# A change to a kernel

A Trainium2 kernel in raw Bass. Each change is traced through the code before it is run; then its result is given, and at the end why.

## The inputs

From the reference program:

~~~python
kernel_name = 'mk_gnn_preln_d2_gnn_r8_f81a59'
~~~

The reference program's inputs, by name, type and shape:

~~~text
x: float32 [6250, 256]
src: int32 [100000]
dst: int32 [100000]
edge_attr_256: float32 [100000, 256]
L0_gnn_u: float32 [64, 256]
L0_gnn_Wq: float32 [256, 256]
L0_gnn_bq: float32 [256]
L0_gnn_Wk: float32 [256, 256]
L0_gnn_bk: float32 [256]
L0_gnn_Wv: float32 [256, 256]
L0_gnn_bv: float32 [256]
L0_gnn_Wo: float32 [256, 256]
L0_gnn_bo: float32 [256]
L0_gnn_W1: float32 [256, 768]
L0_gnn_b1: float32 [256]
L0_gnn_W2: float32 [256, 256]
L0_gnn_b2: float32 [256]
L1_gnn_W1: float32 [256, 256]
L1_gnn_b1: float32 [256]
L1_gnn_Wn: float32 [512, 256]
L1_gnn_bn: float32 [256]
L1_gnn_w_param: float32 [256]
L1_gnn_b_param: float32 [256]
~~~

## The kernel

This version passes the check below. Parts that the changes do not touch are left out, as marked.

~~~python
import itertools
from contextlib import ExitStack
import concourse.bass as bass
from concourse import mybir
F32, F16 = mybir.dt.float32, mybir.dt.float16
I32, I16 = mybir.dt.int32, mybir.dt.int16
ALU = mybir.AluOpType
ACT = mybir.ActivationFunctionType
AX = mybir.AxisListType.X
P = 128
N, E, D = 6250, 100000, 256
HEADS = 8
# ... lines 13 to 19 left out
NWS = -(-N // SW)
GROUPS = 5
SPREAD = 1
G1 = GROUPS - SPREAD
SORTS = G1 + GROUPS
EG = E // GROUPS
KP = 125
COLS = EG // KP
TILES = -(-EG // P)
TAILS = NWS - 1
JT = TILES + TAILS
JW = -(-JT // 4) * 4
LOADS = 8
NLOC = 160
BOTH = NLOC + TILES
TREST = TILES - P
TURN = 512 - P
RING = 64
SLOTS, TB = 5, 4
BEATS = -(-TILES // TB)
OHS = 12
QUAD = 4
SEGS = 7
WSEG = NWS // SEGS
BATCH = 4
BATCHES = COLS // BATCH
COLUMN_OPS = 4
COUNT_ATOM = SEGS
CC_ATOM = COUNT_ATOM + 3
PLACE_ATOM = CC_ATOM + 5
PRE_ATOM = PLACE_ATOM + 13
PW = 3
PRES = -(-NWS // PW)
TREE_ATOM = PRE_ATOM + PRES
SPLIT_ATOM = TREE_ATOM + 8
RANK_ATOMS = SPLIT_ATOM + 4
FINAL_ATOM = RANK_ATOMS + BATCHES * COLUMN_OPS + 5
TURN_ATOM = FINAL_ATOM + 5
BIAS_ATOM = FINAL_ATOM + 9
# ... lines 59 to 64 stand in the diff
EPS = 1e-5
FMAX = 3.4028234663852886e38
EB = 4
EB = 4
EBLK = EB * P
EBLKS = -(-SPREAD * EG // EBLK)
ELAST = (SPREAD * EG - (EBLKS - 1) * EBLK) // EB
EARLY = 16
ETILES = EB * EBLKS
COPIES = 4
AROWS = NBLK * P
FSLOTS = 4
PIECES = 8
FILLS = (4, 7, 7, 7)
PIECE = AROWS // P * D // PIECES
ESLOTS = 4
MSLOTS = 6
QSLOTS = 3
XLOADS = 16 * CBODIES
FIRST = 13
WBLOCK = 6
CSTEP = (EBLKS - FIRST) // (NW + 2)
KEY0 = 1024
assert NWS % SEGS == 0 and NW % CHB == 0 and COLS % BATCH == 0 and BOTH <= 512 and RING & (RING - 1) == 0 and NWS * SW >= N
assert (SPREAD * EG) % EB == 0 and EBLKS <= P and EARLY % 2 == 0 and ETILES % COPIES == 0 and N + P < AROWS and CSTEP >= 1 and 2 * FIRST >= NW
TAIL = N - (NBLK - 2) * P
VECS = ["bq", "bk", "bv", "bo", "b1", "lb1", "wp", "bp"]
class Chain:
    def __init__(self, eng, sem, base=0):
        self.eng, self.sem, self.base, self.n = eng, sem, base, 0
    def mark(self, ins):
        self.n += 1
        ins.then_inc(self.sem, 1)
    def sync(self):
        self.eng.wait_ge(self.sem, self.base + self.n)
# ... lines 100 to 105 stand in the diff
        def sb(name, shape, dt=F32):
            return ctx.enter_context(nc.sbuf_tensor(name, shape, dt))
        def sem(name):
            return ctx.enter_context(nc.semaphore(name))
        y0_dram = nc.dram_tensor("y0_scratch", (NW, P, CH), F32).ap()
        aggc_dram = [nc.dram_tensor(f"agg_copy{r}", (AROWS, D), F32).ap() for r in range(COPIES)]
        pre_dram = nc.dram_tensor("pre_scratch", (NW, P, CH), F32).ap()
        ht_dram = nc.dram_tensor("ht_scratch", (NW, P, CH), F32).ap()
        brow_dram = nc.dram_tensor("column_starts", (2, NWS * COLS), F16).ap()
        g_dram = nc.dram_tensor("g_table", (NBLK * P, D), F32).ap()
        g_chunks = g_dram.rearrange("(c j p) f -> c p j f", p=P, j=2)
        agg = sb("agg", [P, NW * CH])
        store = sb("store", [P, (NW + 2 * CHB) * CH])
        oh = sb("oh", [P, CHB * CH])
        dist = sb("dist", [P, 2 * CH])
        msk = sb("msk", [P, NWS * COLS], F16)
        cum = sb("cum", [P, NWS * COLS], F16)
        hits = sb("hits", [P, BATCH * P], F16)
        win = sb("win", [P, SORTS * COLS], F16)
        v1 = sb("v1", [P, SORTS * COLS], F16)
        v2 = sb("v2", [P, SORTS * COLS], F16)
        rtab = sb("rtab", [P, COLS], F16)
        ttab = sb("ttab", [P, COLS], F16)
        idx_all = sb("idx_all", [P, 2 * TILES], I32)
        nloc_all = sb("nloc_all", [P, 2 * JT])
# ... lines 131 to 136 stand in the diff
        sbias = sb("sbias", [P, 2, HEADS])
        dec_a = sb("dec_a", [P, 2 * P], I32)
        dec_b = sb("dec_b", [P, 2], I32)
        dec_c = sb("dec_c", [P, COLS], I32)
        place = sb("place", [P, COLS], I32)
        w1bT = sb("w1bT", [P, KD * D])
        w2T = sb("w2T", [P, KD * D])
        lw1 = sb("lw1", [P, KD, D])
        wn = sb("wn", [P, 2 * KD, D])
        b2bc = sb("b2bc", [P, D])
        bnbc = sb("bnbc", [P, D])
        ident = sb("ident", [P, P])
        tri = sb("tri", [P, P])
        ones = sb("ones", [P, P])
        zr = sb("zr", [P, BOTH], F16)
        iota1 = sb("iota1", [P, SW])
        iota2 = sb("iota2", [P, JT, 2], F16)
# ... lines 154 to 157 left out
        toti = sb("toti", [P, NWS], I32)
# ... lines 159 to 193 left out
        tmov = spare[:, 0:2 * BATCH * TILES].rearrange("p (b n) -> p b n", b=2)
        after = RING * D + BATCH * TILES
        jobtile = store[:, after:after + JT]
        pick = store[:, after + JT:after + 3 * JT].rearrange("p (a n) -> p a n", a=2)
        turned = store[:, after + 3 * JT:after + 3 * JT + 2 * P].rearrange("p (a n) -> p a n", a=2)
        node16 = hits[:, 0:TILES]
        node16i = node16.bitcast(I16)
        nodes = hits[:, NLOC:NLOC + 2 * TILES].bitcast(F32)
# ... lines 202 to 212 left out
        keys = msk[:, 0:4 * GROUPS * COLS].bitcast(I32)
        sort_keys = keys[:, SPREAD * COLS:2 * GROUPS * COLS]
        rows0 = msk[:, 4 * GROUPS * COLS:4 * GROUPS * COLS + 2 * G1 * COLS].bitcast(I32)
        part_a = cum[:, 0:2 * SORTS * COLS].bitcast(I32)
# ... lines 217 to 224 left out
        at = [0]
# ... lines 226 to 231 left out
        scol, dcol, skey, seen, firsts = (area(ETILES).rearrange("p (j b) -> p j b", j=EB) for _ in range(5))
        idx1 = area(ETILES).rearrange("p (b j) -> p b j", j=EB).bitcast(I32)
# ... lines 234 to 236 left out
        raw_src, src_rows = area(EBLK).bitcast(I32), area(EBLK)
# ... lines 238 to 242 left out
        def wTk(t, k):
            return t[:, k * D:(k + 1) * D]
        def vec(name, k):
            c = 2 * VECS.index(name) + k
            return vcol[:, c:c + 1]
        s_keys, s_w, s_w3, s_vec = (sem(n) for n in ("s_keys", "s_w", "s_w3", "s_vec"))
        s_gi, s_p = sem("s_gpconst"), sem("s_vprologue")
        s_wt, s_wtc, s_we = sem("s_wt"), sem("s_wtc"), sem("s_we")
        s_attv, s_attp = sem("s_attention_vector"), sem("s_attention_tensor")
        VC, K8, QKC, YC, MC = range(1, 6)
        VT, QK, Y, M = range(1, 5)
        s_sort, s_cnt, s_pre, s_w2, s_offr = (sem(n) for n in ("s_sort", "s_cnt", "s_pre", "s_w2", "s_offr"))
        s_mask, s_cc, s_start, s_startd, s_startl = (sem(n) for n in
                                                     ("s_mask", "s_colcount", "s_colstart", "s_startstore", "s_startload"))
        s_pf, s_pfd = sem("s_prefix"), sem("s_placed")
        s_col, s_colmm, s_scat, s_dec = (sem(n) for n in ("s_col", "s_colmm", "s_scat", "s_dec"))
        s_hit, s_code, s_lag = sem("s_hit"), sem("s_code"), sem("s_lag")
# ... lines 260 to 265 stand in the diff
        s_h, s_tp, s_hT, s_sc, s_scv = (sem(n) for n in ("s_h", "s_tp", "s_hT", "s_sc", "s_scv"))
        s_d, s_e, s_po, s_w9, s_a1, s_pv = (sem(n) for n in ("s_d", "s_e", "s_po", "s_w9", "s_a1", "s_pv"))
        s_z, s_z2 = sem("s_aggzero"), sem("s_aggzero2")
        s_zt, s_src, s_rows, s_srct, s_scol = (sem(n) for n in ("s_zerotile", "s_src", "s_srcrows", "s_srctr", "s_scol"))
        s_zf = [sem(f"s_copyzero{r}") for r in range(COPIES)]
        s_el = [sem(f"s_edges{q}") for q in range(ESLOTS)]
        s_sr, s_same, s_first, s_ix, s_m1, s_mg = (sem(n) for n in
                                                  ("s_srow", "s_same", "s_first", "s_index", "s_sum1", "s_merged"))
        s_sa = [sem(f"s_scatter{r}") for r in range(COPIES)]
        s_fc = s_el
        s_fa, s_ft, s_fe = sem("s_foldadd"), sem("s_foldtr"), sem("s_foldout")
        s_wg, s_wtr = sem("s_weight"), sem("s_weighttr")
        s_xl = [sem(f"s_xl{q}") for q in range(CHB)]
        s_xb, s_p1, s_t1, s_r, s_p2, s_x1, s_bn = (sem(n) for n in
                                                  ("s_xb", "s_p1", "s_t1", "s_r", "s_p2", "s_x1", "s_bn"))
        s_yl = [sem(f"s_yl{q}") for q in range(CHB)]
        s_ys = [sem(f"s_ys{q}") for q in range(CHB)]
# ... lines 283 to 299 left out
            if a < RANK_ATOMS:
                return 0.6 if TREE_ATOM <= a < SPLIT_ATOM else 0.35
            if a < FINAL_ATOM - 5:
                return 0.42
            return 0.3
        WORK = list(itertools.accumulate((job_weight(a) for a in range(ATOMS)), initial=0.0))
        def spread_over(budgets):
            total = list(itertools.accumulate(budgets))
            cuts = [0] + [sum(w <= WORK[-1] * c / total[-1] + 1e-6 for w in WORK) - 1 for c in total]
            return [range(a, b) for a, b in zip(cuts, cuts[1:])]
        HEADED = spread_over([0.95 if t < TAILS else 1.37 for t in range(LAST_STEP)])
        PLAIN = spread_over([1.0] * LAST_STEP)
        BLOCKS = spread_over([1.0] * (WBLOCK + 1) + [2.0] * (FIRST - WBLOCK - 1) + [0.76] * (EBLKS - 2 - FIRST)) + [range(0)] * 2
        HEADED += [range(0)] * (TILES - LAST_STEP)
        PLAIN += [range(0)] * (TILES - LAST_STEP)
        STAGES = (range(0, G1), range(G1, SORTS))
        def steps(stage):
# ... lines 317 to 329 stand in the diff
        NTH = {job: n for n, job in enumerate(ORDER)}
        JOBS1 = G1 * JT
        def atoms_at(stage, g, t):
            if g not in STAGES[stage] or g + 1 >= SORTS:
                return range(0)
            return (PLAIN if g == STAGES[stage][0] else HEADED)[t]
        def beat_of(g, t):
# ... lines 337 to 342 stand in the diff
            stop = next(n for n in range(p + 1, JT + 1) if n in (TILES, JT) or n % LOADS == 0)
            return slice(g % 2 * JW + p, g % 2 * JW + stop)
        def table(g, n, width):
            at = g % 2 * width + n
            return slice(at, at + 1)
        def copy_of(t):
            return t % 2 if t < EARLY else t % COPIES
        def nth_on_copy(t):
            return sum(copy_of(i) == copy_of(t) for i in range(t))
        def loads_before(q):
            return 16 * len(range(q, EBLKS, ESLOTS))
        def rows_of(b):
            return P if b + 1 < EBLKS else ELAST
        def chunk_of(b):
            return (b - FIRST) // CSTEP if b >= FIRST and (b - FIRST) % CSTEP == 0 and (b - FIRST) // CSTEP < NW else None
        def after_chunk(b):
            return chunk_of(b - 1) if b else None
# ... lines 360 to 362 left out
        def _(sp):
# ... lines 364 to 373 left out
            for n, key in enumerate(("src", "dst")):
# ... lines 375 to 378 left out
            for n, name in enumerate(VECS):
# ... lines 380 to 412 left out
            for b in range(EBLKS):
# ... lines 414 to 416 left out
                    if n < NW:
                        x_stat(n)
                if b + ESLOTS < EBLKS:
                    edge_load(b + ESLOTS)
                if b == FIRST - 1:
                    for n in range(CHB):
                        x_norm(n)
                elif chunk_of(b) is not None and chunk_of(b) + CHB < NW:
                    x_norm(chunk_of(b) + CHB)
                if chunk_of(b) is not None and chunk_of(b) >= 2:
                    pre_store(chunk_of(b) - 2)
            for n in range(NW - 2, NW):
                pre_store(n)
            sp.wait_ge(s_z, 1)
            for r in range(COPIES):
                for n in range(sum(FILLS[:r]), sum(FILLS[:r + 1])):
                    sp.dma_start(agg[:, n * CH:(n + 1) * CH].rearrange("p (j f) -> p j f", j=2),
# ... lines 434 to 439 stand in the diff
            def x_chunk(n):
                q = n % CHB
                if n >= CHB:
                    sp.wait_ge(s_x1, n - CHB + 1)
                sp.dma_start(pre[:, n * CH:(n + 1) * CH], pre_dram[n]).then_inc(s_yl[q], 16)
                x_rows(n)
            for n in range(NW):
                x_chunk(n)
            def y0_store(n):
                sp.wait_ge(s_y0, n + 1)
                sp.dma_start(y0_dram[n], agg[:, n * CH:(n + 1) * CH]).then_inc(s_ys[n % CHB], 16)
            def ht_store(n):
                sp.wait_ge(s_ht, n + 1)
                sp.dma_start(ht_dram[n], pre[:, n * CH:(n + 1) * CH]).then_inc(s_hs, 16)
            def g_store(n):
                sp.wait_ge(s_gc, n + 1)
                sp.dma_start(g_chunks[n], slot2k(ring, CHB + n % CHB).rearrange("p (j f) -> p j f", j=2)).then_inc(s_gs[n % CHB], 16)
            for n in range(NW + 3):
                if n < NW:
                    y0_store(n)
                if 1 <= n <= NW:
                    ht_store(n - 1)
                if n >= 3:
# ... lines 463 to 468 stand in the diff
                if n < LASTS:
                    sp.wait_ge(s_fy, n + 1)
                else:
                    sp.wait_ge(s_fy2, n - LASTS + 1)
                at = pre[:, n * CH:(n + 1) * CH].rearrange("p (j f) -> p j f", j=2)
                if n == NW - 1:
                    sp.dma_start(out[N - TAIL:N, :], at[0:TAIL, 0, :]).then_inc(s_fs, 16)
                else:
                    sp.dma_start(out[n * WIN:(n + 1) * WIN, :].rearrange("(j p) f -> p j f", p=P), at).then_inc(s_fs, 16)
            for n in range(NW):
                q = n % CHB
                sp.wait_ge(s_bm, n + 1)
                sp.dma_start(slot2k(ring, CHB + q), ht_dram[n]).then_inc(s_xl[q], 16)
                sp.dma_start(pre[:, n * CH:(n + 1) * CH], y0_dram[n]).then_inc(s_fl[n // CHB], 16)
                if n >= 2 * CHB + 4:
                    result(n - 2 * CHB - 4)
            for n in range(NW - 2 * CHB - 4, NW):
# ... lines 486 to 488 left out
        def _(gp):
            gp.memset(zeros, 0.0).then_inc(s_zt, 1)
            gp.iota(rows0[0:KP, :], pattern=[[0, G1], [1, COLS]], base=0, channel_multiplier=COLS).then_inc(s_gi, 1)
            gp.iota(dec_a[:, :], pattern=[[1, 2 * P]], base=0, channel_multiplier=0).then_inc(s_gi, 1)
            gp.iota(dec_b[:, 0:2], pattern=[[P, 2]], base=0, channel_multiplier=1).then_inc(s_gi, 1)
            gp.memset(ones[:, :], 1.0).then_inc(s_gi, 1)
            gp.memset(zr[:, :], 0.0).then_inc(s_gi, 1)
            gp.wait_ge(s_gi, 5)
            gp.affine_select(out=tri[:, :], in_=ones[:, :], compare_op=ALU.is_gt, fill=0.0, base=0,
                             pattern=[[1, P]], channel_multiplier=-1).then_inc(s_gi, 1)
            gp.affine_select(out=ident[:, :], in_=ones[:, :], compare_op=ALU.is_equal, fill=0.0, base=0,
                             pattern=[[1, P]], channel_multiplier=-1).then_inc(s_gi, 1)
            gp.memset(pick16[:, :], 0.0).then_inc(s_gi, 1)
            gp.wait_ge(s_gi, 8)
            gp.memset(pick16[:, NWS - 1:NWS], 1.0).then_inc(s_gi, 1)
            gp.affine_select(out=tri16[:, :], in_=tri[:, :], compare_op=ALU.is_gt, fill=1.0, base=KP,
                             pattern=[[0, P]], channel_multiplier=-1).then_inc(s_gi, 1)
            for t in range(ETILES):
                b, j, r = t // EB, t % EB, copy_of(t)
                if j == 0:
                    gp.wait_ge(s_ix, b + 1)
                if j % 2 == 0:
                    gp.wait_ge(s_mg, t // 2 + 1)
                if nth_on_copy(t) == 0:
                    gp.wait_ge(s_zf[r], 16)
                else:
                    gp.wait_ge(s_sa[r], 16 * nth_on_copy(t))
                gp.indirect_dma_start(out=aggc_dram[r][:, :], out_offset=bass.IndirectOffsetOnAxis(ap=idx1[:, b, j:j + 1], axis=0),
                                      in_=merged[:, t // 2 % MSLOTS, (t % 2) * D:(t % 2 + 1) * D], in_offset=None,
                                      compute_op=ALU.add).then_inc(s_sa[r], 16)
            for r in range(COPIES):
                gp.wait_ge(s_sa[r], 16 * sum(copy_of(t) == r for t in range(ETILES)))
            gp.sem_inc(s_z, 1)
            gp.wait_ge(s_a1, 2 + NW)
            gp.wait_ge(s_ps, 16 * NW)
            def fold_piece(to, by, n):
                into, off = (aggc_dram[r].rearrange("(p c) f -> p (c f)", p=P)[:, n * PIECE:(n + 1) * PIECE] for r in (to, by))
                gp.dma_start(into, off, accum_op=ALU.add).then_inc(s_fa, 16)
            def gathers(table_dram, g):
                gp.wait_ge(s_dec, g + 1)
                stage = 0 if g < G1 else 1
                for t in range(TILES):
                    at, done = g * TILES + t, 0
                    old_g, old_t = divmod(at - RING, TILES)
                    if at >= RING and old_g in STAGES[stage]:
# ... lines 534 to 540 stand in the diff
                                          in_offset=bass.IndirectOffsetOnAxis(ap=idx_all[:, table(g, t, TILES)], axis=0)
                                          ).then_inc(s_g[beat_of(g, t) % SLOTS], 16)
                    n = t // 8
                    if t % 8 == 7 and g < 2 and n < PIECES:
                        if g and n == 0:
                            gp.wait_ge(s_fa, 16 * PIECES)
                        fold_piece(1, 2 + g, n)
            for g in range(G1):
                gathers(a["edge_attr"], g)
            def clear(n):
                gp.wait_ge(s_ys[n % CHB], 16 * (n // CHB) + 16)
                gp.memset(agg[:, n * CH:(n + 1) * CH], 0.0).then_inc(s_z2, 1)
            for n in range(NW):
                gp.wait_ge(s_h2, n + 1)
                at = agg[:, n * CH:(n + 1) * CH]
                gp.tensor_tensor(at, at, slot2k(ring, n % CHB), ALU.add).then_inc(s_y0, 1)
                if n >= 4:
# ... lines 558 to 560 left out
            for q in range(CHB):
                gp.wait_ge(s_gs[q], 16 * CBODIES)
            gp.wait_ge(s_hs, 16 * NW)
            for g in range(G1, SORTS):
                gathers(g_dram[:, :], g)
            for n in range(LASTS):
                if n % CHB == 0:
                    gp.wait_ge(s_fl[n // CHB], 16 * CHB)
                    gp.wait_ge(s_nr, n // CHB + 1)
                for j in range(2):
                    at = agg[:, n * CH + j * D:n * CH + (j + 1) * D]
                    r = gp.tensor_scalar(at, at, rstd[:, 2 * n + j:2 * n + j + 1], 0.0, ALU.mult, ALU.max)
                r.then_inc(s_o, 1)
                gp.wait_ge(s_o, n + 1)
                at = pre[:, n * CH:(n + 1) * CH]
                gp.tensor_tensor(at, at, agg[:, n * CH:(n + 1) * CH], ALU.add).then_inc(s_fy, 1)
        @block.scalar
        def _(act):
# ... lines 579 to 592 left out
            def weights_ready():
                for n, (dst, src) in enumerate(((w1aT, pt[0]), (w1bT, pt[2]), (w1cT, pt[3]), (w2T, pt[2]), (woT, pt[0]))):
# ... lines 595 to 597 left out
                act.activation(wexp[:, :], vcol[:, 2 * VECS.index("wp"):2 * VECS.index("wp") + 2], ACT.Exp).then_inc(s_we, 1)
# ... lines 599 to 627 left out
            for b in range(EBLKS):
                n, last = chunk_of(b), after_chunk(b)
# ... lines 630 to 637 left out
                if last is not None:
                    act.wait_ge(s_d, last + 1)
                    act.activation(soft[:, 1, last % 2, :], soft[:, 0, last % 2, :], ACT.Exp).then_inc(s_e, 1)
# ... lines 641 to 650 left out
                elif chunk_of(b - CSTEP) == NW - 1:
                    weights_out(NW - 1)
                    pre_out(NW - 1)
            def distances(q):
                for n in range(QUAD * q, min(QUAD * q + QUAD, len(ORDER))):
# ... lines 656 to 660 left out
                    r = act.activation(distv[:, n % (2 * QUAD), :], iota1[:, :], ACT.Abs, bias=nloc_all[:, table(g, p, JT)])
# ... lines 662 to 668 left out
            def stage_onehots(first, last):
                distances(first)
                for q in range(first, last):
                    if q + 1 < last:
# ... lines 673 to 759 left out
        def _(dve):
            def ts(o, i, a1, a2, o0, o1=None):
                return dve.tensor_scalar(o, i, a1, a2, o0, o1) if o1 is not None else dve.tensor_scalar(o, i, a1, a2, o0)
# ... lines 763 to 771 left out
            pc.mark(dve.tensor_copy(iota2[:, :, :], dec_a[:, 0:JT].unsqueeze(2).to_broadcast([P, JT, 2])))
            pc.mark(dve.tensor_copy(iotac[:, :], dec_b[:, 0:2]))
            pc.mark(ts(low[:, :], tri[:, :], -1.0, 1.0, ALU.mult, ALU.add))
            pc.mark(dve.tensor_copy(ident16[:, :], ident[:, :]))
            pc.mark(ts(trash[:, :], dec_b[:, 0:1], float(N), None, ALU.add))
            pc.do(dve.memset(src_rows, float(N + P)))
# ... lines 778 to 782 left out
            dve.sem_inc(s_rows, 1)
            dve.wait_ge(s_srct, 1)
            pc.do(dve.tensor_copy(scol[:, :, :], pS[:, 0:ETILES].rearrange("p (j b) -> p j b", j=EB)))
            pc.mark(ts(dcol[:, :, :], scol[:, :, :], trash[:, :], None, ALU.subtract))
            pc.do(ts(key16[:, :, :], scol[:, :, :], float(KEY0), None, ALU.add))
            pc.do(dve.tensor_copy(skey[:, :, :], key16.bitcast(F16)[:, :, :]))
            dve.sem_inc(s_scol, 1)
            dve.wait_ge(s_keys, 32)
            pc.do(ts(part_a[K, :], sort_keys[K, :], 7, None, ALU.logical_shift_right))
            pc.do(dve.tensor_copy(win[K, :], part_a[K, :]))
            pc.do(ts(v2i[K, :], sort_keys[K, :], float(KEY0), None, ALU.add))
            half = G1 * COLS
            pc.mark(ts(v1i[K, 0:half], rows0[K, :], float(KEY0), None, ALU.add))
            pc.do(ts(v1i[K, half:], keys[K, 0:GROUPS * COLS], float(KEY0), None, ALU.add))
            def weights_ready():
# ... lines 798 to 801 left out
                for n, (w, bias, dst) in enumerate(((wk_raw, "bk", k8), (wv_raw, "bv", v8))):
# ... lines 803 to 805 left out
                    pc.do(dve.tensor_reduce(kv[:, n, :], dot, AX, ALU.add))
                    c = 2 * VECS.index(bias)
                    pc.do(dve.tensor_tensor(kv[:, n, :], kv[:, n, :], vcol[:, c:c + 2], ALU.add))
                    for k in range(KD):
                        pc.mark(ts(dst[:, k, :], maskh[:, k, :], kv[:, n, k:k + 1], None, ALU.mult))
                    pc.sync()
                dve.sem_inc(s_attv, 1)
                dve.wait_ge(s_attp, QK)
                pc.mark(dve.tensor_copy(qk[:, :, :], pR[:, 384:384 + KD * HEADS].rearrange("p (k h) -> p k h", k=KD)))
                for j in range(2):
                    pc.mark(ts(sbias[:, j, :], pR[:, 416:416 + HEADS], float(DH) ** -0.5, None, ALU.mult))
                pc.sync()
                dve.sem_inc(s_attv, 1)
# ... lines 819 to 823 left out
                dve.sem_inc(s_attv, 1)
# ... lines 825 to 828 left out
            def ln_coefs(which):
                me, mo, qe, qo = (st[:, :, c] for c in (1, 4, 2, 5))
                pc.mark(dve.tensor_tensor(mean[:, :], me, mo, ALU.add))
                pc.mark(dve.tensor_tensor(var[:, :], me, mo, ALU.subtract))
                pc.mark(dve.tensor_tensor(nmr[:, :], qe, qo, ALU.add))
                pc.sync()
                pc.mark(dve.tensor_tensor(var[:, :], var[:, :], var[:, :], ALU.mult))
                pc.mark(ts(mean[:, :], mean[:, :], 0.5, None, ALU.mult))
                pc.mark(ts(nmr[:, :], nmr[:, :], 1.0 / D, EPS, ALU.mult, ALU.add))
                pc.sync()
                pc.do(dve.scalar_tensor_tensor(out=var[:, :], in0=var[:, :], scalar=0.25, in1=nmr[:, :],
                                               op0=ALU.mult, op1=ALU.add))
                dve.sem_inc(s_var, 1)
# ... lines 842 to 845 left out
                dve.sem_inc(s_ln, 1)
            m3 = msk[K, :].rearrange("p (w f) -> p w f", w=NWS)
            p3 = cum[K, :].bitcast(I16).rearrange("p (w f) -> p w f", w=NWS)
            def rank_atom(sig, chain, n):
# ... lines 850 to 859 left out
                elif n < CC_ATOM:
                    pass
                elif n == CC_ATOM:
                    dve.wait_ge(s_cc, sig + 1)
                    do(dve.tensor_copy(colcnt, pS[0:NWS, 0:COLS]))
                elif n == CC_ATOM + 1:
                    do(dve.tensor_tensor_scan(colend, colcnt, colcnt, 0.0, ALU.add, ALU.max))
                elif n == CC_ATOM + 2:
                    ts(diag, ident[0:NWS, 0:NWS], colend[:, COLS - 1:COLS], None, ALU.mult).then_inc(s_cnt, 1)
                elif n == CC_ATOM + 3:
                    do(dve.tensor_tensor(colstart, colend, colcnt, ALU.subtract))
                elif n == CC_ATOM + 4:
                    pass
                elif n == PLACE_ATOM:
# ... lines 874 to 876 left out
                elif n == PLACE_ATOM + 1:
                    do(ts(colstart, colstart, startc[0:NWS, :], None, ALU.add))
                    do(dve.tensor_tensor_scan(endr[:, :], totf[:, :], totf[:, :], 0.0, ALU.add, ALU.max))
                elif n == PLACE_ATOM + 2:
                    do(dve.tensor_copy(brow[:, 0:COLS], colstart))
                    do(dve.tensor_tensor(startr[:, :], endr[:, :], totf[:, :], ALU.subtract))
                elif n == PLACE_ATOM + 3:
                    dve.tensor_tensor(brow[:, COLS:], colstart, brow[:, 0:COLS], ALU.subtract).then_inc(s_start, 1)
                    do(dve.tensor_copy(toti[:, :], startr[:, :]))
                elif n == PLACE_ATOM + 4:
                    do(ts(toti[:, :], toti[:, :], 7, None, ALU.logical_shift_right))
                elif n == PLACE_ATOM + 5:
                    do(dve.tensor_tensor(firstj[:, :], toti[:, :], dec_a[:, 0:NWS], ALU.add))
                elif n == PLACE_ATOM + 6:
                    do(dve.tensor_tensor(cmpw[:, :, 0:NWS], iotac[:, :].unsqueeze(2).to_broadcast([P, 2, NWS]),
                                         firstj[:, :].unsqueeze(1).to_broadcast([P, 2, NWS]), ALU.is_ge))
                elif n == PLACE_ATOM + 7:
                    do(dve.tensor_reduce(w2c[:, :], cmpw[:, :, 0:NWS], AX, ALU.add))
                elif n == PLACE_ATOM + 8:
                    ts(w2c[:, :], w2c[:, :], float(SW), float(SW), ALU.mult, ALU.subtract).then_inc(s_w2, 1)
                elif n < PRE_ATOM:
                    pass
                elif n < TREE_ATOM:
# ... lines 900 to 904 left out
                elif n < SPLIT_ATOM:
# ... lines 906 to 909 left out
                    do(dve.tensor_tensor(target, p3[:, to:to + count, :], p3[:, to + by:to + by + count, :], ALU.add))
                elif n == SPLIT_ATOM:
                    do(ts(dec_c[K, :], place[K, :], 7, None, ALU.logical_shift_right))
                    do(ts(place[K, :], place[K, :], P - 1, None, ALU.bitwise_and))
                elif n == SPLIT_ATOM + 1:
                    do(dve.tensor_copy(rtab[K, :], place[K, :]))
                    do(dve.tensor_copy(ttab[K, :], dec_c[K, :]))
                elif n == SPLIT_ATOM + 2:
                    pass
                elif n == SPLIT_ATOM + 3:
                    dve.sem_inc(s_rank, 1)
            first = Chain(dve, s_sort)
            def column_atom(sig, n):
# ... lines 923 to 932 left out
                if op == 0:
                    if at >= 2:
                        dve.wait_ge(s_colmm, at - 1)
                    dve.tensor_tensor(grid(tmov[K, b, :], TILES), numbers(TILES), pairs(ttab, 0)(TILES), ALU.is_equal)
                elif op == 1:
# ... lines 938 to 946 left out
            def final_atom(sig, n):
                w128 = pR[:, 128:128 + JT]
                if n == 0:
                    dve.wait_ge(s_offr, sig + 1)
                    dve.scalar_tensor_tensor(out=jobtile, in0=w128, scalar=-1.0 / SW, in1=dec_a[:, 0:JT],
                                             op0=ALU.mult, op1=ALU.add).then_inc(s_lag, 1)
                    ts(off_all[:, sig % 2 * JW:sig % 2 * JW + JT], pR[0:1, 128:128 + JT], float(D // SW), None, ALU.mult)
                elif n == 1:
                    dve.wait_ge(s_lag, 4 * sig + 1)
                    for k in range(2):
                        r = ts(pick[:, k, :], jobtile, iotac[:, k:k + 1], -1.0, ALU.is_equal, ALU.mult)
                    r.then_inc(s_pick, 1)
                    ts(lagr[:, :], jobtile[0:1, :], float(sig * TILES), None, ALU.add).then_inc(s_lag, 1)
                elif n == 2:
                    dve.wait_ge(s_lag, 4 * sig + 2)
                    ts(lagr[:, :], lagr[:, :], RING - 1, None, ALU.bitwise_and).then_inc(s_lag, 1)
                elif n == 3:
                    dve.wait_ge(s_scat, sig + 1)
                    dve.tensor_copy(code[:, :], pS[:, 0:TILES]).then_inc(s_code, 1)
# ... lines 966 to 971 stand in the diff
                    ts(idx_all[:, sig % 2 * TILES:(sig % 2 + 1) * TILES], codei[:, :], float(base - KEY0), float(base),
                       ALU.add, ALU.max).then_inc(s_dec, 1)
                    dve.wait_ge(s_code, 2 * sig + 2)
                    ts(nodes, node16i, float(KEY0), None, ALU.subtract).then_inc(s_node, 1)
                elif n == BIAS_ATOM - FINAL_ATOM - 1:
                    dve.wait_ge(s_turn, sig + 1)
                    dve.tensor_copy(turned[:, 0, :], pS[:, TURN:TURN + P])
                    dve.tensor_copy(turned[0:TREST, 1, :], pR[0:TREST, TURN:TURN + P]).then_inc(s_node, 1)
                elif n == ATOMS - FINAL_ATOM - 1:
                    dve.wait_ge(s_nl, 2 * sig + 1)
                    dve.wait_ge(s_lag, 4 * sig + 4)
                    dve.tensor_copy(nloc_all[:, sig % 2 * JT:(sig % 2 + 1) * JT], w128).then_inc(s_nl, 1)
                    dve.sem_inc(s_off, 1)
            def sort_atom(sig, a):
                if a < RANK_ATOMS:
                    rank_atom(sig, first, a)
                elif a < RANK_ATOMS + BATCHES * COLUMN_OPS:
                    column_atom(sig, a - RANK_ATOMS)
                elif a >= FINAL_ATOM:
                    final_atom(sig, a - FINAL_ATOM)
            offsets = {}
            def add_job(g, p):
                n = NTH[g, p]
                if g == 0:
                    for r in range(COPIES):
                        if p == 2 * sum(FILLS[:r]):
                            dve.wait_ge(s_zf[r], 16 + 16 * FILLS[r])
                if load_starts(p):
                    _, values = nc.values_load_multi_w_load_instructions(
                        off_all[0:1, load_of(g, p)], [mybir.EngineType.DVE], min_val=0, max_val=(NWS - 1) * D,
                        skip_runtime_bounds_check_because="a count of at most 48 times 256")
                    offsets.update(((g, p + i), v) for i, v in enumerate(values))
                off = offsets.pop((g, p))
                to = agg[:, bass.ds(off, D)]
                if n:
                    dve.wait_ge(s_acc, n)
                dve.tensor_tensor(to, pt[n % TB][:, 0:D], to, ALU.add).wait_op(s_mm, n + 1, "sem-ge").then_inc(s_acc, 1)
            def tiles(stage):
                for g, t in steps(stage):
# ... lines 1011 to 1024 stand in the diff
                    dve.wait_ge(s_m1, 2 * (b - QSLOTS) + 2)
                for j in range(EB):
                    r = dve.scalar_tensor_tensor(out=same[:, b % QSLOTS, j, :], in0=pt[1][:, j * P:(j + 1) * P],
                                                 scalar=skey[:, j, b:b + 1], in1=low[:, :],
                                                 op0=ALU.is_equal, op1=ALU.mult, accum_out=seen[:, j, b:b + 1])
                r.then_inc(s_same, 1)
            def first_rows(b):
                dve.wait_ge(s_same, b + 1)
                dve.scalar_tensor_tensor(out=firsts[:, :, b], in0=seen[:, :, b], scalar=1.5, in1=dcol[:, :, b],
                                         op0=ALU.is_lt, op1=ALU.mult).then_inc(s_first, 1)
            def targets(b):
                dve.wait_ge(s_first, b + 1)
                ts(idx1[:, b, :], firsts[:, :, b], trash[:, :], None, ALU.add).then_inc(s_ix, 1)
            def stats(n):
                dve.wait_ge(s_xl[n % CHB], 16 * (n // CHB) + 16)
                for j in range(2):
                    r = dve.bn_stats(st[:, 2 * n + j, :], slot2k(ring, n % CHB)[:, j * D:(j + 1) * D])
                r.then_inc(s_bn0, 1)
            def scores(n):
                dve.wait_ge(s_sc, n + 1)
                sc, d = soft[:, 2, n % 2, :].rearrange("p (j h) -> p j h", j=2), soft[:, 0, n % 2, :]
                dve.scalar_tensor_tensor(out=sc, in0=pt[0][:, 0:2 * HEADS].rearrange("p (j h) -> p j h", j=2),
                                         scalar=float(DH) ** -0.5, in1=sbias[:, :, :], op0=ALU.mult, op1=ALU.add).then_inc(s_scv, 1)
# ... lines 1048 to 1057 left out
            for b in range(EBLKS):
                n, last = chunk_of(b), after_chunk(b)
                atoms = BLOCKS[b]
                half = len(atoms) // 2
                if b == WBLOCK:
                    weights_ready()
                if last is not None:
                    weights(last)
                for k in atoms[:half]:
# ... lines 1067 to 1073 left out
                for k in atoms[half:]:
# ... lines 1075 to 1083 left out
            def fold_in(n):
                dve.wait_ge(s_fc[n % FSLOTS], loads_before(n % FSLOTS) + 16 * (n // FSLOTS + 1))
                at = agg[:, n * CH:(n + 1) * CH]
                dve.tensor_tensor(at, fold[n % FSLOTS], at, ALU.add).then_inc(s_fi, 1)
            def add_sums(n):
# ... lines 1089 to 1091 left out
                dve.tensor_tensor(pc_, pt[n % 2][:, :], pc_, ALU.add).then_inc(s_t1, 1)
# ... lines 1093 to 1096 left out
            for n in range(NW):
# ... lines 1098 to 1105 left out
                dve.tensor_tensor(x2, x2, b2bc[:, :].unsqueeze(1).to_broadcast([P, 2, D]), ALU.add).then_inc(s_xb, 1)
                dve.wait_ge(s_xb, n + 1)
                dve.wait_ge(s_p2, n + 1)
                dve.tensor_tensor(agg[:, n * CH:(n + 1) * CH], pt[2 + n % 2][:, :], xq, ALU.add).then_inc(s_x1, 1)
# ... lines 1110 to 1118 left out
            def ht_out(n):
                dve.wait_ge(s_p3, n + 1)
                for m in range(KD):
                    r = ts(pre[:, n * CH + m * WIN:n * CH + (m + 1) * WIN], pt[2 + n % 2][:, m * WIN:(m + 1) * WIN], vec("lb1", m), 0.0,
                           ALU.add, ALU.max)
# ... lines 1124 to 1141 left out
            def ratio(n):
# ... lines 1143 to 1145 left out
                ts(slot2k(ring, q), sums_at[q][:, :], 1e-6, 0.9999999, ALU.max, ALU.min).then_inc(s_v4, 1)
            def unsigmoid(n):
# ... lines 1148 to 1151 left out
                for m in range(KD):
                    h = slot2k(ring, q)[:, m * WIN:(m + 1) * WIN]
                    r = ts(h, h, vec("bp", m), rwexp[:, m:m + 1], ALU.subtract, ALU.mult)
                r.then_inc(s_c, 1)
            def bundle(n):
                dve.wait_ge(s_bm, n + CHB + 1)
                bc = bnbc[:, :].unsqueeze(1).to_broadcast([P, 2, D])
                dve.tensor_tensor(agg[:, n * CH:(n + 1) * CH].rearrange("p (j f) -> p j f", j=2),
                                  pt[n % CHB % 2][:, :].rearrange("p (j f) -> p j f", j=2), bc, ALU.add).then_inc(s_bd, 1)
            def scale(n):
# ... lines 1162 to 1166 left out
                ts(rtop[:, at], tops[:, at], 1e-30, None, ALU.max).then_inc(s_top, 1)
                dve.wait_ge(s_top, 2 * n + 2)
                dve.reciprocal(rtop[:, at], rtop[:, at]).then_inc(s_tr, 1)
            def norm_in(i):
                dve.wait_ge(s_sqd, CHB * (i + 1))
                at = slice(i * 2 * CHB, (i + 1) * 2 * CHB)
                ts(var[:, at], ss[:, at], 2.0 ** -100, None, ALU.max).then_inc(s_nv, 1)
            def norm_out(i):
                dve.wait_ge(s_nq, i + 1)
                at = slice(i * 2 * CHB, (i + 1) * 2 * CHB)
                pc.do(ts(mean[:, at], tops[:, at], 1e30, None, ALU.min))
                pc.do(dve.tensor_tensor(var[:, at], var[:, at], mean[:, at], ALU.mult))
                pc.mark(ts(nmr[:, at], var[:, at], FMAX ** 0.5, None, ALU.is_le))
                pc.do(ts(var[:, at], var[:, at], 1e-12, None, ALU.max))
# ... lines 1181 to 1184 left out
            for n in range(NW):
# ... lines 1186 to 1193 left out
                elif n > CHB and n % CHB == 3:
# ... lines 1195 to 1200 left out
            for n in range(LASTS, NW):
                dve.wait_ge(s_o2, n - LASTS + 1)
                at = pre[:, n * CH:(n + 1) * CH]
                dve.tensor_tensor(at, at, agg[:, n * CH:(n + 1) * CH], ALU.add).then_inc(s_fy2, 1)
        @block.tensor
        def _(pe):
            for s, n in ((s_tp, CHB), (s_scv, 1), (s_a1, 2),
                         (s_pv, 2), (s_bm, CHB), (s_bd, 2)):
                pe.sem_inc(s, n)
# ... lines 1210 to 1217 left out
            def weights_ready():
# ... lines 1219 to 1225 left out
                for n, (w, c0, p) in enumerate(((w1_raw, 0, pt[0]), (w1_raw, 2, pt[2]), (w1_raw, 4, pt[3]), (w2_raw, 0, pt[2]),
# ... lines 1227 to 1264 left out
            def prefix(sig, i):
# ... lines 1266 to 1268 left out
                elif i >= 2:
# ... lines 1270 to 1275 left out
            def job_windows(alone):
                for j in range(2):
                    width = min(P, JT - j * P)
# ... lines 1279 to 1281 left out
            def turn_nodes(sig):
                pe.wait_ge(s_node, 2 * sig + 1)
                pe.transpose(pS[:, TURN:TURN + P], nodes[:, 0:P], ident[:, :])
                pe.transpose(pR[0:TREST, TURN:TURN + P], nodes[:, P:TILES], ident[:, :]).then_inc(s_turn, 1)
            def job_biases(sig):
                pe.wait_ge(s_pick, sig + 1)
                pe.wait_ge(s_node, 2 * sig + 2)
                mm(pR[:, 128:128 + JT], turned[:, 0, :], pick[:, 0, :], True, False, True)
                mm(pR[:, 128:128 + JT], turned[0:TREST, 1, :], pick[0:TREST, 1, :], False, False, True)
# ... lines 1291 to 1298 left out
            def columns(sig, batch):
# ... lines 1300 to 1304 left out
                for a in range(BATCH // 2):
                    for i in range(2):
                        mm(pS[:, 0:TILES], column(ohr[K, b, 0, :], a, i), column(tmov[K, b, :], a, i), False, False, True)
                        r = mm(pS[:, NLOC:NLOC + TILES], column(ohr[K, b, 1, :], a, i), column(tmov[K, b, :], a, i), False, False, True)
                r.then_inc(s_colmm, 1)
            def sort_atom(sig, a):
                if 1 <= a <= SEGS:
                    column_counts(sig, a - 1)
                elif a == CC_ATOM + 3:
# ... lines 1314 to 1328 left out
                elif a == BIAS_ATOM:
# ... lines 1330 to 1389 left out
            for b in range(EBLKS):
                n = chunk_of(b)
                atoms = BLOCKS[b]
                half = len(atoms) // 2
# ... lines 1394 to 1402 left out
                elif n is None and chunk_of(b - CSTEP) == NW - 1:
                    weight_transpose(NW - 1)
                for k in atoms[:half]:
# ... lines 1406 to 1411 left out
                    weighted(n - 1)
                elif n is None and chunk_of(b - CSTEP) == NW - 1:
                    weighted(NW - 1)
                if n is not None:
                    score_product(n)
                for k in atoms[half:]:
                    sort_atom(0, k)
            slots = {}
            def sum_job(g, p):
                n = NTH[g, p]
                if load_starts(p):
                    _, values = nc.values_load_multi_w_load_instructions(
                        slot_all[0:1, load_of(g, p)], [mybir.EngineType.PE], min_val=0, max_val=(RING - 1) * D,
                        skip_runtime_bounds_check_because="a number below 64 times 256")
                    slots.update(((g, p + i), v) for i, v in enumerate(values))
                slot = slots.pop((g, p))
                if n >= TB:
# ... lines 1429 to 1441 stand in the diff
                        sort_atom(g + 1, a)
            pe.wait_ge(s_pv, 2 + NW)
            tiles(0)
            def fold_transpose(n):
                pe.wait_ge(s_fi, n + 1)
                if n >= 2:
                    pe.wait_ge(s_fe, n - 1)
                for j in range(2):
                    for k in range(KD):
                        r = pe.transpose((pA, pB)[n % 2][:, k * WIN + j * P:k * WIN + (j + 1) * P],
                                         agg[:, n * CH + j * D + k * P:n * CH + j * D + (k + 1) * P], ident[:, :])
                r.then_inc(s_ft, 1)
            def sums_product(n):
                pe.wait_ge(s_fe, n + 1)
                if n >= 2:
                    pe.wait_ge(s_t1, n - 1)
                for m in range(KD):
# ... lines 1459 to 1563 left out
~~~

## The check

Each version is built for the chip and then run in the instruction-level simulator with its race detector on. The run must end, and the outputs must be finite and agree with the reference within bounds. A version can fail by a data race, a semaphore race, a deadlock, NaN or inf, wrong values, a read of memory that it has not written, or a refusal by the build. The simulator fills memory that was never written with NaN and refuses most reads of bytes that still belong to an earlier tile.

## Change 1, to the kernel above

~~~diff
--- before.py
+++ after.py
@@ -59,6 +59,8 @@
 ATOMS = FINAL_ATOM + 13
 LAG = 5
 LAST_STEP = 146
+LEAD = 48
+NEEDS = -(-(JT - 1) // TB) + 1
 CHB = 5
 CBODIES = NW // CHB
 LASTS = NW - CHB
@@ -100,6 +102,9 @@
     def do(self, ins):
         self.mark(ins)
         self.sync()
+def hold(eng, sem, value):
+    eng.wait_ge(sem, value)
+    eng.nop(nofuse=True)
 def gnn_program(nc, a, out):
     ctx = ExitStack()
     with ctx:
@@ -131,6 +136,7 @@
         off_all = sb("off_all", [1, 2 * JW], I32)
         slot_all = sb("slot_all", [1, 2 * JW], I32)
         lagr = sb("lagr", [1, JT], I32)
+        need_all = sb("need_all", [1, NEEDS], I32)
         code = sb("code", [P, TILES], F16)
         trash = sb("trash", [P, 1])
         soft = sb("soft", [P, 3, 2, 2 * HEADS])
@@ -260,6 +266,7 @@
         s_node, s_pick, s_turn, s_nl = (sem(n) for n in ("s_node", "s_pick", "s_turn", "s_jobbias"))
         s_g = [sem(f"s_rows{b}") for b in range(SLOTS)]
         s_abs, s_oh, s_mm, s_acc = (sem(n) for n in ("s_abs", "s_oh", "s_mm", "s_acc"))
+        s_land, s_need = sem("s_beatlanded"), sem("s_beatsneeded")
         s_rank, s_off = sem("s_rank"), sem("s_offsets")
         s_ps, s_hs, s_fi = sem("s_prestore"), sem("s_htstore"), sem("s_foldin")
         s_var, s_sq, s_ln = sem("s_var"), sem("s_sqrt"), sem("s_lncoef")
@@ -317,13 +324,19 @@
             for g in STAGES[stage]:
                 for t in range(TILES):
                     yield g, t
-            for t in range(TAILS):
-                yield STAGES[stage][-1] + 1, t
+            if STAGES[stage][-1] not in LASTG:
+                for t in range(TAILS):
+                    yield STAGES[stage][-1] + 1, t
+        LASTG = (SORTS - 1,)
+        def quick_jobs(t):
+            return t if t <= LEAD else LEAD + -(-(t - LEAD) * (JT - LEAD) // (TILES - LEAD))
         def jobs_at(stage, g, t):
             jobs = []
             if t < TAILS and g - 1 in STAGES[stage]:
                 jobs.append((g - 1, TILES + t))
-            if g in STAGES[stage]:
+            if g in LASTG:
+                jobs += [(g, p) for p in range(quick_jobs(t), quick_jobs(t + 1))]
+            elif g in STAGES[stage]:
                 jobs.append((g, t))
             return jobs
         ORDER = [job for stage in range(2) for g, t in steps(stage) for job in jobs_at(stage, g, t)]
@@ -337,6 +350,8 @@
             return g * BEATS + t // TB
         def rows_landed(beat):
             return 16 * sum(TB if b % BEATS < BEATS - 1 else TILES - TB * (BEATS - 1) for b in range(beat % SLOTS, beat + 1, SLOTS))
+        def landed_before(g, t):
+            return LASTG.index(g) * BEATS + t // TB
         def load_starts(p):
             return p == TILES or p % LOADS == 0
         def load_of(g, p):
@@ -434,6 +449,10 @@
                                  aggc_dram[0].rearrange("(c j p) f -> c p j f", p=P, j=2)[n]).then_inc(s_zf[r], 16)
             for sig in range(1, G1 + 1):
                 column_starts(sig)
+            def forward(g):
+                for t in range(0, TILES, TB):
+                    sp.wait_ge(s_g[beat_of(g, t) % SLOTS], rows_landed(beat_of(g, t)))
+                    sp.sem_inc(s_land, 1)
             sp.wait_ge(s_a1, 2 + NW)
             sp.wait_ge(s_mm, JOBS1)
             sp.wait_ge(s_ps, 16 * NW)
@@ -463,6 +482,7 @@
                     g_store(n - 3)
             for sig in range(G1 + 1, SORTS):
                 column_starts(sig)
+            forward(LASTG[0])
             sp.wait_ge(s_mm, len(ORDER))
             sp.wait_ge(s_hs, 16 * NW)
             def result(n):
@@ -534,7 +554,10 @@
                         done = NTH[old_g, old_t + TAILS] + 1
                     old = beat_of(g, t) - SLOTS
                     if t % TB == 0 and old // BEATS in STAGES[stage]:
-                        done = max(done, NTH[old // BEATS, old % BEATS * TB] + 1)
+                        if old // BEATS in LASTG:
+                            gp.wait_ge(s_land, landed_before(old // BEATS, old % BEATS * TB) + 1)
+                        else:
+                            done = max(done, NTH[old // BEATS, old % BEATS * TB] + 1)
                     if done:
                         gp.wait_ge(s_mm, done)
                     gp.indirect_dma_start(out=store[:, at % RING * D:(at % RING + 1) * D], out_offset=None, in_=table_dram,
@@ -966,6 +989,14 @@
                     dve.tensor_copy(node16, pS[:, NLOC:NLOC + TILES]).then_inc(s_code, 1)
                     dve.wait_ge(s_lag, 4 * sig + 3)
                     ts(slot_all[:, sig % 2 * JW:sig % 2 * JW + JT], lagr[:, :], 8, None, ALU.logical_shift_left).then_inc(s_lag, 1)
+                    if sig in LASTG:
+                        last = LASTG.index(sig)
+                        need = need_all[:, last * NEEDS:(last + 1) * NEEDS]
+                        dve.tensor_copy(need, jobtile[0:1, 0:JT:TB]).then_inc(s_need, 1)
+                        dve.wait_ge(s_need, 3 * last + 1)
+                        ts(need, need, TB.bit_length() - 1, None, ALU.logical_shift_right).then_inc(s_need, 1)
+                        dve.wait_ge(s_need, 3 * last + 2)
+                        ts(need, need, float(last * BEATS + 1), None, ALU.add).then_inc(s_need, 1)
                 elif n == 4:
                     dve.wait_ge(s_code, 2 * sig + 1)
                     base = (SPREAD + sig) * EG if sig < G1 else 0
@@ -1011,14 +1042,15 @@
                     if t == 0 and g in STAGES[stage]:
                         dve.wait_ge(s_off, g + 1)
                     jobs, atoms = jobs_at(stage, g, t), atoms_at(stage, g, t)
-                    half = len(atoms) // 2 if len(jobs) == 2 else len(atoms)
+                    half = len(atoms) // 2 if len(jobs) >= 2 else len(atoms)
                     for a in atoms[:half]:
                         sort_atom(g + 1, a)
-                    add_job(*jobs[0])
+                    for job in jobs[:1]:
+                        add_job(*job)
                     for a in atoms[half:]:
                         sort_atom(g + 1, a)
-                    if len(jobs) == 2:
-                        add_job(*jobs[1])
+                    for job in jobs[1:]:
+                        add_job(*job)
             def find_same(b):
                 dve.wait_ge(s_sr, b + 1)
                 if b >= QSLOTS:
@@ -1429,13 +1461,27 @@
                     pe.wait_ge(s_acc, n - TB + 1)
                 mm(pt[n % TB][:, 0:D], ohv[:, n % OHS, :], store[:, bass.ds(slot, D)], True, True
                    ).wait_op(s_oh, n + 1, "sem-ge").then_inc(s_mm, 1)
+            def await_tiles(last, k):
+                at = last * NEEDS + k
+                if k % LOADS == 0:
+                    stop = (last + 1) * NEEDS if k + LOADS > NEEDS else at + LOADS
+                    _, values = nc.values_load_multi_w_load_instructions(
+                        need_all[0:1, at:stop], [mybir.EngineType.PE], min_val=1, max_val=BEATS)
+                    needs.update(((last, k + i), v) for i, v in enumerate(values))
+                hold(pe, s_land, needs.pop((last, k)))
+            needs = {}
             def tiles(stage):
                 for g, t in steps(stage):
                     for g_, p in jobs_at(stage, g, t):
                         if p == 0:
-                            pe.wait_ge(s_off, g + 1)
-                        if p < TILES and p % TB == 0:
-                            beat = beat_of(g, p)
+                            pe.wait_ge(s_off, g_ + 1)
+                            if g_ in LASTG:
+                                pe.wait_ge(s_need, 3 * LASTG.index(g_) + 3)
+                        if g_ in LASTG:
+                            if p % TB == min(p, 1):
+                                await_tiles(LASTG.index(g_), -(-p // TB))
+                        elif p < TILES and p % TB == 0:
+                            beat = beat_of(g_, p)
                             pe.wait_ge(s_g[beat % SLOTS], rows_landed(beat))
                         sum_job(g_, p)
                     for a in atoms_at(stage, g, t):
~~~

### Trace

1. The hunks in order.
   - Constants: `LEAD = 48` and `NEEDS`.
   - `hold`: a wait plus a nop.
   - Buffer `need_all` [1, NEEDS] I32; semaphores `s_land` and `s_need`.
   - `steps`: no tail steps after the last group. `LASTG = (8,)`, `quick_jobs`, and `jobs_at` altered for group 8. New `landed_before`.
   - SP: `forward`, run after the last `column_starts`.
   - GpSimd: in group 8 the beat reuse wait moves from `s_mm` to `s_land`.
   - DVE: `final_atom` n == 3 writes `need_all`; its job loop takes any job count.
   - PE: `await_tiles` replaces the direct `s_g` waits for group 8.

2. Numbers. EG = 20000, so TILES = 157. The bound "at most 48 times 256" gives NWS = 49 and TAILS = 48. JT = 205, BEATS = 40, G1 = 4, SORTS = 9. NEEDS = ceil(204/4) + 1 = 52. The slice `jobtile[0:1, 0:JT:TB]` takes 0, 4, ..., 204, which is 52 elements and matches `need`.

3. Does the new job list cover every job once? For t <= 48, `quick_jobs(t)` is t. At t = 49 it is 48 + ceil(157/109) = 50, so step 48 has jobs 48 and 49. At t = 157 it is 48 + 157 = 205. The ranges tile 0..204. Steps 0..47 of group 8 carry one tail of group 7 and one own job; later steps carry one or two. No step is empty, none has three. `ORDER` keeps 9 × 205 entries, so `JOBS1` and the `len(ORDER)` wait keep their meaning. Stage 0 ends in group 3, not in `LASTG`, and keeps its tail steps.

4. Do DVE and PE issue jobs in one order? PE walks `jobs_at` in order. DVE issues `jobs[:1]` and then `jobs[1:]`, and both sides index by `NTH`. Group 8 has no atoms because `g + 1 >= SORTS`. PSUM tile `pt[n % TB]` is still guarded by `s_acc` at n - TB + 1.

5. Which jobs wait for which tile? The test is `p % TB == min(p, 1)`. p = 0 passes with k = 0; p = 1 with k = 1; p = 5 with k = 2; p = 201 with k = 51. p = 204 has remainder 0 and does not wait. k runs 0..51 in order, 52 pops. Wait k uses `jobtile[4k]` and covers jobs 4k-3..4k. This is enough only if jobtile never falls. From `firstj = (start >> 7) + w`, starts strictly increase by at least 1, so at most one window opens per job, and job minus window index is nondecreasing. jobtile[204] is 204 - 48 = 156. Job 204 is covered by k = 51.

6. Value of the wait. `need` = (tile >> 2) + 1: shift `TB.bit_length() - 1` is 2, base `last * BEATS + 1` is 1. Tile 0 gives 1, tile 156 gives 40, within min 1 and max 40. jobtile is a whole number, exact in fp32, so the int32 copy is exact.

7. Is `need_all` ordered? DVE waits `s_lag` 4*sig+1 in n == 1 before any later jobtile read. The copy increments `s_need`, the shift waits for 1, the add waits for 2, and PE waits `3 * 0 + 3` at p == 0 before its first load. The Trainium skill says a same-engine read after write needs a semaphore, and every link here has one. Sort 8 is the last, so nothing rewrites jobtile or `need_all` under a reader. Loads: k = 0, 8, ..., 40 take 8 values; k = 48 has 56 > 52, so stop is 52 and four values come.

8. SP's forwarding. `forward(8)` loops t = 0, 4, ..., 156, 40 beats, each waiting `s_g[beat % 5] >= rows_landed(beat)` and then incrementing `s_land`. Beat 39 holds one tile and `rows_landed` counts it as 1. Can a later beat's increments fill this wait? Beat 325 shares slot 0 with beat 320. GpSimd, at t = 20, has old = 320, in `LASTG`, and waits `s_land >= 1` before issuing beat 325. For t = 0..16 the old beats are 315..319 in group 7, covered by the `s_mm` branch, and PE's `elif` still waits `s_g` for those. The skill's warning about two DMAs in flight sharing a semaphore is therefore met between beats; inside a beat only the full sum is waited for, so all four have landed.

9. Is the data ordered to PE? DMA completes into `s_g`, SP waits, SP increments `s_land`, PE waits in `hold`. The increment sits on SP, a sequencer, after its own wait, and stands for the wait and not for engine work. The only incrementer of `s_land` is SP, so a PE or GpSimd wait names one increment.

10. Ring reuse. Gather (8, t) waits for job `old_t + TAILS`. jobtile[p] >= p - 48, so after that job tile old_t has no reader left. This rests on `NTH` from the new order. For t = 20, old_t is 113 of group 7, job 161, tail at step 4. For t = 100, old tile 36 of group 8, job 84. Both are real.

11. Deadlock? Job p of group 8 can need tile at most p + 3, rounded to a beat end p + 6. That gather waits for job p + 6 - 64 + 48 = p - 10, earlier in PE order. In the early part, tile s + 6 waits for the tail at step s - 10, also earlier. From beat 325 on, slot reuse for beat b waits only on landing of b - 5. SP reaches `forward` after `column_starts(8)`, whose `s_start` comes from atoms in group 7; PE in group 7 does not wait for `s_land`. No cycle appears. SP's previous next wait was `s_mm` at `len(ORDER)`, so nothing it owes is delayed.

12. After the stage, store is reused behind `s_mm` at `len(ORDER)`, which PE reaches only after `s_land` 40. The beats PE no longer watches are all watched by SP.

13. Legality. PE loads registers from `slot_all` already, so `need_all` at partition 0 is the same form. Strided fp32 to int32 copy is an SBUF access at partition 0. `wait_ge` with a loaded value and the bounds check without a skip reason are new; the Trainium skill does not say how the builder treats them. `nop(nofuse=True)` keeps the wait on its own instruction, and PE's matmul keeps its own `s_oh` wait. `need_all` adds 208 bytes per partition; the total cannot be formed. `wait_ge(s_off, g_ + 1)` equals the old value since p == 0 occurs only with g_ == g.

14. The ACT distance lines are left out; they index `ORDER`, whose length and pairing hold. The riskiest access is PE's dynamic-slot read of `store` in group 8, closed by `hold(pe, s_land, needs.pop((last, k)))` with jobtile[4k] bounding its jobs. No fault was found, so a pass is forecast, the residual risk being the register-valued wait.

Verdict before the run: it passes the check (chance of passing: 80 in 100).

### Result

The version passed the check. It also gave the right result on a Trainium2 chip.

## Why change 1 passed

A near version deadlocked:

~~~text
DeadlockException: Deadlock detected!
simulate(): machine quiescent with 24 timeline(s) still parked — deadlock:
  core 0 I-11347: parked on SemWait { wait: SyncWait { sync_type: semaphore, id: 141, ant_name: Some("s_mm"), wait_mode: sem_ge_imm, wait_value: Some(774), wait_reg: None }, receive_overhead_ns: 8 }
  core 0 I-337: parked on SemWait { wait: SyncWait { sync_type: semaphore, id: 141, ant_name: Some("s_mm"), wait_mode: sem_ge_imm, wait_value: Some(820), wait_reg: None }, receive_overhead_ns: 0 }
[cut]
~~~

From that version to this one:

~~~diff
--- before.py
+++ after.py
@@ -337,5 +337,5 @@
             if g in LASTG:
                 jobs += [(g, p) for p in range(quick_jobs(t), quick_jobs(t + 1))]
-            else:
+            elif g in STAGES[stage]:
                 jobs.append((g, t))
             return jobs
~~~

The easiest place to break is `jobs_at` in a trailing step of stage 0. `steps(0)` yields (3, t) and then 48 tail steps (4, t). Group 4 is not in `STAGES[0]`, so only `(3, TILES + t)` belongs there. `elif g in STAGES[stage]:` keeps the count at 4 × 205 = 820 = `JOBS1`.

The near version's bare `else` also appends (4, t). Jobs before the tail steps number 157 + 3 × 205 = 772; (3, 157) makes 773, and the next is (4, 0). PE then wants group 4's rows through `s_g`. GpSimd gathers them from `g_dram` only in stage 1, after work behind the end of stage 0. SP waits at `sp.wait_ge(s_mm, JOBS1)`.

The message fits: one wait on `s_mm` at 820, one at 774, which is one more than 773. The PE wait on `s_g` is likely; the visible text names neither it nor the owner of the 774 wait. The kernel before the change had `if g in STAGES[stage]:`, which gave the same protection.

The rule comes from the code: a stage may issue only jobs whose gathers that stage can make. For group 8, PE waits on `s_land` by `need_all`, and SP raises it only after each beat's full count. The version also gave the right result on a chip.

The trace in hindsight. The forecast was right. Steps 5, 8 and 11 decided it: jobtile[4k] bounds jobs 4k-3 to 4k, SP forwards only full beats, and job p's last needed gather waits for job p - 10. Step 3 noted that stage 0 "keeps its tail steps" but never evaluated `jobs_at(0, 4, t)`, the spot where the near version hung; it closed the count without the guard that holds it. Step 13's statement on `nop(nofuse=True)` was a guess, and step 14 rested on left-out ACT lines. The result settles that the build takes the register-valued wait.

To carry over. When a change rewrites a schedule generator's branches, evaluate it for trailing steps whose group belongs to the next stage, and check that the stage's job total still equals the constant that other engines wait for (here 820).
